# A change to a kernel

A Trainium2 kernel in raw Bass. Each change is traced through the code before it is run; then its result is given, and at the end why.

## The inputs

The reference program's inputs, by name, type and shape:

~~~text
x: float32 [32, 64, 288]
cond_1152: float32 [32, 288]
L0_cond_P: float32 [288, 64]
L0_cond_W: float32 [2016, 288]
L0_cond_b: float32 [2016]
L1_cond_W_qkv: float32 [288, 864]
L1_cond_b_qkv: float32 [864]
L1_cond_W_proj: float32 [288, 288]
L1_cond_b_proj: float32 [288]
L1_cond_W_fc1: float32 [288, 1152]
L1_cond_b_fc1: float32 [1152]
L1_cond_W_fc2: float32 [1152, 288]
L1_cond_b_fc2: float32 [288]
L1_cond_W_ada: float32 [288, 1728]
L1_cond_b_ada: float32 [1728]
~~~

## The kernel

This version passes the check below. Parts that the changes do not touch are left out, as marked.

~~~python
from contextlib import ExitStack
from math import factorial
import numpy as np
import concourse.bass as bass
from concourse import mybir
ALU = mybir.AluOpType
ACT = mybir.ActivationFunctionType
AX = mybir.AxisListType
F32 = mybir.dt.float32
B, L, C = 32, 64, 288
H, DH = 16, 18
D = 64
FF = 4 * C
KC, NK = 96, C // 96
NP = B // 2
G = 2
NG = NP // G
GT = G * 128
# ... lines 19 to 21 left out
SQUARINGS = 5
TERMS = 5
# ... lines 24 to 26 left out
C_ID = 0
C_ID2 = 128
C_M1 = C_ID2 + 64
C_M2 = C_M1 + 32
C_NGT = C_M2 + 32
C_LE = C_NGT + 64
C_LV = C_LE + 64
C_UP = C_LV + 6 * 64
# ... lines 35 to 42 stand in the diff
    c[i, C_ID + i] = 1
    c[i, C_ID2 + i % 64] = 1
    r, q = np.arange(32)[:, None], np.arange(32)[None, :]
    for p in range(4):
        top = p % 2 == 0
        c[32 * p:32 * p + 32, C_M1:C_M1 + 32] = (q > r) if top else -1.0 * (q < r)
        c[32 * p:32 * p + 32, C_M2:C_M2 + 32] = -1.0 * (q < r) if top else (q > r)
    i, j = np.arange(64)[:, None], np.arange(64)[None, :]
    c[:64, C_NGT:C_NGT + 64] = -1.0 * (i > j)
    c[:64, C_LE:C_LE + 64] = i <= j
    for level in range(6):
        s = 1 << level
        c[:64, C_LV + 64 * level:C_LV + 64 * level + 64] = ((i // s) % 2 == 0) & (j // s == i // s + 1)
    c[:64, C_UP:C_UP + 64] = j > i
# ... lines 57 to 63 stand in the diff
    with ExitStack() as ctx:
        def sb(name, shape):
            return ctx.enter_context(nc.sbuf_tensor(name, shape, F32))
        def sem(name):
            return ctx.enter_context(nc.semaphore(name))
        ps = ctx.enter_context(nc.psum_tensor("ps", [128, 8, 512], F32))
        cst = sb("cst", [128, NCONST])
# ... lines 71 to 75 left out
        wf1 = sb("wf1", [KC, NK, FF])
        wf2 = sb("wf2", [128, NF, C])
        bqs, bks = sb("bqs", [128, 4]), sb("bks", [128, 4])
        bvs, bps, bf2s = sb("bvs", [128, C]), sb("bps", [128, C]), sb("bf2s", [128, C])
        bf1s = sb("bf1s", [128, NF])
# ... lines 81 to 87 stand in the diff
        eT = sb("eT", [KC, NK, B])
        areaA = sb("areaA", [128, NK * NP * 128 + 768])
        xTs = areaA[0:KC, 0:NK * 2048].rearrange("p (k t) -> p k t", k=NK)
        hx = areaA[:, 0:NF * GT].rearrange("p (n t) -> p n t", n=NF)
        hg = areaA[:, NF * GT:2 * NF * GT].rearrange("p (n t) -> p n t", n=NF)
        hs = areaA[:, 2 * NF * GT:3 * NF * GT].rearrange("p (n t) -> p n t", n=NF)
        areaB = sb("areaB", [128, NK * 6 * C])
        wada = areaB[0:KC, :].rearrange("p (k n) -> p k n", k=NK)
        Pm = areaB[:, 0:2048].rearrange("p (r q m) -> p r q m", r=4, q=4)
        Pt = areaB[:, 2048:4096].rearrange("p (r q m) -> p r q m", r=4, q=4)
# ... lines 98 to 104 stand in the diff
        areaD = sb("areaD", [128, 2048])
        Fm = areaD[:, 0:1024].rearrange("p (n j) -> p n j", n=NP)
        Am = areaD[:, 1024:2048].rearrange("p (n j) -> p n j", n=NP)
        Vb = areaD[:, 0:G * 8 * 4 * VW].rearrange("p (g n b v) -> p g n b v", g=G, n=8, b=2)
        oN = areaD[:, 1216 + 0:1216 + G * 2 * 8 * DH].rearrange("p (g b n d) -> p g b n d", g=G, b=2, n=8)
        areaE = sb("areaE", [128, 2048])
        zT = areaE[:, 0:1024].rearrange("p (n t) -> p n t", n=NP)
        wT = areaE[:, 1024:2048].rearrange("p (n t) -> p n t", n=NP)
# ... lines 113 to 131 stand in the diff
        Z, Zt = sb("Z", [D, D]), sb("Zt", [D, D])
        Ztl = sb("Ztl", [D, 6, D])
        X, Xt = sb("X", [D, D]), sb("Xt", [D, D])
        P1, P2 = sb("P1", [D, D]), sb("P2", [D, D])
        tV = sb("tV", [D, D])
        Fq = sb("Fq", [D, 2, D])
        Us = sb("Us", [KC, NK, D])
        Ut = sb("Ut", [128, C])
        hT = sb("hT", [KC, NK, GT])
        xn = sb("xn", [128, G, C])
        st = sb("st", [128, G, 6])
        mv = sb("mv", [128, G, 2])
        ve = sb("ve", [128, G])
        held = sb("held", [1, 1])
# ... lines 146 to 152 stand in the diff
        ld_w, ld_m, ld_f = sem("ld_w"), sem("ld_m"), sem("ld_f")
        s_silu, s_exp = sem("s_silu"), sem("s_exp")
# ... lines 155 to 164 stand in the diff
        a_Q, a_q, a_K, a_k, a_V, a_v = (sem(n) for n in ("a_Q", "a_q", "a_K", "a_k", "a_V", "a_v"))
        a_S, a_mx, a_sub, a_exp, a_PT, a_pt = (sem(n) for n in ("a_S", "a_mx", "a_sub", "a_exp", "a_PT", "a_pt"))
        a_PV, a_rd, a_o, a_OT, a_ot, a_Y, a_y, a_res = (sem(n) for n in (
            "a_PV", "a_rd", "a_o", "a_OT", "a_ot", "a_Y", "a_y", "a_res"))
        s_vz = sem("s_vz")
        m_st, m_rs, m_xn, m_T, m_mod, m_hT = (sem(n) for n in ("m_st", "m_rs", "m_xn", "m_T", "m_mod", "m_hT"))
        m_F, m_sq, m_hx, m_in, m_th, m_g = (sem(n) for n in ("m_F", "m_sq", "m_hx", "m_in", "m_th", "m_g"))
        m_Y, m_y, m_res, m_out = (sem(n) for n in ("m_Y", "m_y", "m_res", "m_out"))
        out_t = out.rearrange("(n t) c -> t n c", t=128)
# ... lines 174 to 182 stand in the diff
            sp.dma_start(wada, Wada).then_inc(ld_ada, 16)
            sp.dma_start(bac[:], bada_col).then_inc(ld_ada, 16)
# ... lines 185 to 191 stand in the diff
            for b in range(2):
                for half in range(2):
                    at = 64 * b + 32 * half
                    sp.dma_start(Fm[at:at + 32], rows[b]).then_inc(ld_f, 16)
            with sp.Fori(0, NG) as u:
                sp.wait_ge(m_res, 2 * u + 2)
                sp.dma_start(out_t[:, bass.ds(G * u, G)], xs[:, bass.ds(G * u, G)]).then_inc(m_out, 16)
            sp.wait_ge(m_out, 16 * NG)
        @block.gpsimd
        def _(pool):
            for t, src in ((wq, Wq), (wk, Wk), (wv, Wv), (wp, Wp), (bqs, bq), (bks, bk), (bvs, bv), (bps, bp)):
# ... lines 203 to 213 stand in the diff
            def shift(mod, done, n, which, g):
                pool.wait_ge(mod, n)
                pool.tensor_tensor(hT[:].rearrange("p k (b t) -> p k b t", b=4),
                                   hT[:].rearrange("p k (b t) -> p k b t", b=4),
                                   adaT[:, which, :, bass.ds(4 * g, 4)].unsqueeze(3).broadcast_to([KC, NK, 4, L]),
                                   ALU.add).then_inc(done, 1)
            def residual(yready, done, n, g, gate):
                pool.wait_ge(yready, n)
                pool.tensor_tensor(tp[:], tp[:], gate[:, bass.ds(G * g, G)], ALU.mult).then_inc(done, 1)
                pool.wait_ge(done, 2 * n - 1)
                pool.tensor_tensor(xs[:, bass.ds(G * g, G)], xs[:, bass.ds(G * g, G)], tp[:], ALU.add).then_inc(done, 1)
# ... lines 225 to 250 left out
            with pool.Fori(1, NG - 1) as u:
                mstep(u, True, True)
            mstep(NG - 1, True, False)
            residual(m_y, m_res, NG, NG - 1, gate_m)
        @block.scalar
# ... lines 256 to 267 stand in the diff
                    nc.scalar.activation(kT[:, c], ps[:, 6 + c // 2, 256 * (c % 2):256 * (c % 2) + 256],
                                         ACT.Identity, bias=bks[:, c:c + 1]).then_inc(a_k, 1)
            def ot_out(n):
                act.wait_ge(a_OT, n)
                for g in range(G):
                    for q in range(2):
                        src = ps[0:72, 6 + g, :].rearrange("p (b q h t) -> p q h b t", b=2, q=2, h=2)[:, q]
                        nc.scalar.activation(oT[:, g, q].rearrange("p h (b t) -> p h b t", b=2), src,
                                             ACT.Copy).then_inc(a_ot, 1)
# ... lines 277 to 280 left out
            def pt_out(n):
                for r in range(4):
                    act.wait_ge(a_PT, 4 * n - 3 + r)
                    nc.scalar.activation(Pt[:, r].rearrange("p q m -> p (q m)"), ps[:, r, :], ACT.Copy).then_inc(a_pt, 1)
# ... lines 285 to 299 left out
            def mstep(u):
# ... lines 301 to 307 left out
                nc.scalar.activation(hs, hs, ACT.Tanh, scale=GELU_C).then_inc(m_th, 1)
# ... lines 309 to 311 left out
        def _(dve):
            v = nc.vector
            count = [0]
            def link(ins):
# ... lines 316 to 373 stand in the diff
            v.tensor_copy(Vn[:], ps[0:KC, 0, 0:NK * D].rearrange("p (k d) -> p k d", k=NK)).then_inc(s_dv, 1)
            link(v.tensor_scalar(tV[:], AT[:, 0:D], tauc[:, 0:1], None, ALU.mult))
            dve.wait_ge(s_pe, 2)
            link(v.tensor_scalar(Z[:], ps[0:D, 1, 0:D], tauc[:, 0:1], None, ALU.mult))
            link(v.tensor_tensor(Z[:], Z[:], cst[0:D, C_UP:C_UP + D], ALU.mult))
            v.tensor_tensor(Zl[:], Z[:].unsqueeze(1).broadcast_to([D, 6, D]),
                            cst[0:D, C_LV:C_LV + 384].rearrange("p (l j) -> p l j", l=6), ALU.mult).then_inc(s_dv, 1)
            dve.wait_ge(s_pe, 3)
            v.tensor_copy(Ztl[:], ps[0:D, 2, 0:384].rearrange("p (l j) -> p l j", l=6)).then_inc(s_dv, 1)
            v.tensor_tensor(X[:], i64, Zl[:, 0], ALU.subtract).then_inc(s_dv, 1)
            dve.wait_ge(s_dv, 3)
            v.tensor_tensor(Xt[:], i64, Ztl[:, 0], ALU.subtract).then_inc(s_dv, 1)
            for level in range(1, 6):
                dve.wait_ge(s_pe, 3 + 2 * level - 1)
                v.tensor_copy(P1[:], ps[0:D, 0, 0:D]).then_inc(s_dv, 1)
                v.tensor_copy(P2[:], ps[0:D, 0, D:2 * D]).then_inc(s_dv, 1)
                dve.wait_ge(s_pe, 3 + 2 * level)
                v.tensor_tensor(X[:], X[:], ps[0:D, 1, 0:D], ALU.subtract).then_inc(s_dv, 1)
                v.tensor_tensor(Xt[:], Xt[:], ps[0:D, 1, D:2 * D], ALU.subtract).then_inc(s_dv, 1)
            dve.wait_ge(s_pe, 14)
            v.tensor_copy(Fq[:, 0], ps[0:D, 2, 0:D]).then_inc(s_dv, 1)
            v.tensor_copy(Fq[:, 1], ps[0:D, 2, 0:D]).then_inc(s_dv, 1)
            dve.wait_ge(s_pe, 15)
            v.tensor_tensor(Us[:, 0], cst[0:KC, C_ID:C_ID + D], ps[0:KC, 3, 0:D], ALU.subtract).then_inc(s_dv, 1)
            v.tensor_scalar(Us[:, 1:3], ps[0:KC, 3, D:3 * D].rearrange("p (k d) -> p k d", k=2), -1.0, None,
                            ALU.mult).then_inc(s_dv, 1)
# ... lines 400 to 473 stand in the diff
            for h in range(2):
                dve.wait_ge(s_w, h + 1)
                v.tensor_scalar(wT[:, 8 * h:8 * h + 8], ps[:, 6 + h, :].rearrange("p (n t) -> p n t", n=8),
                                0.5, None, ALU.mult).then_inc(s_ws, 1)
            dve.wait_ge(ld_x, 16)
            for n in range(NP):
                dve.wait_ge(s_xr, n + 1)
                v.tensor_tensor(xs[:, n], xs[:, n], ps[:, n % 4, 0:C], ALU.add).then_inc(s_xrs, 1)
            v.memset(areaD[:, 0:G * 8 * 4 * VW], 0.0).then_inc(s_vz, 1)
# ... lines 483 to 487 left out
            dve.wait_ge(s_xrs, NP)
            def stats(stat, rstd, xnd, n, g):
                for t in range(G):
                    v.bn_stats(st[:, t], xs[:, bass.ds(G * g + t, 1)].rearrange("p a c -> p (a c)")).then_inc(stat[1], 1)
# ... lines 492 to 496 left out
                v.tensor_scalar(ve[:], mv[:, :, 1], LN_EPS, None, ALU.add).then_inc(stat[0], 1)
                dve.wait_ge(rstd, n)
                for t in range(G):
                    v.tensor_scalar(xn[:, t], xs[:, bass.ds(G * g + t, 1)].rearrange("p a c -> p (a c)"),
                                    mv[:, t, 0:1], rs[:, t:t + 1], ALU.subtract, ALU.mult).then_inc(xnd, 1)
            def scale(T, mod, n, which, g):
                dve.wait_ge(T, n)
                src = ps[0:KC, 4:6, :].rearrange("p b n -> p (b n)")[:, 0:NK * GT].rearrange(
                    "p (k b t) -> p k b t", k=NK, b=4)
                v.tensor_tensor(hT[:].rearrange("p k (b t) -> p k b t", b=4), src,
                                adaT[:, which, :, bass.ds(4 * g, 4)].unsqueeze(3).broadcast_to([KC, NK, 4, L]),
                                ALU.mult).then_inc(mod, 1)
            def q_out(n):
                dve.wait_ge(a_Q, n)
                for c in range(4):
                    v.tensor_scalar(qT[:, c], ps[:, 4 + c // 2, 256 * (c % 2):256 * (c % 2) + 256], bqs[:, c:c + 1],
                                    float(DH) ** -0.5, ALU.add, ALU.mult).then_inc(a_q, 1)
            def v_out(n):
                dve.wait_ge(a_V, n)
                for g in range(G):
                    for b in range(2):
                        at = slice(64 * b, 64 * b + 64)
                        v.tensor_tensor(
                            Vb[at, g, :, b].rearrange("p n (h v) -> p n h v", v=VW)[:, :, :, 0:DH],
                            ps[at, 6 + g, 0:C].rearrange("p (n h d) -> p n h d", n=8, h=2),
                            bvs[at, :].rearrange("p (n h d) -> p n h d", n=8, h=2), ALU.add).then_inc(a_v, 1)
            def maxima(n):
# ... lines 524 to 527 left out
                for r in range(4):
                    v.tensor_tensor(Pm[:, r].rearrange("p q (b m) -> p (q b) m", m=L), ps[:, r, :].rearrange("p (q m) -> p q m", m=L),
                                    mx[:, 8 * r:8 * r + 8].unsqueeze(2).broadcast_to([128, 8, L]),
                                    ALU.subtract).then_inc(a_sub, 1)
            def norm(n):
                for g in range(G):
                    dve.wait_ge(a_PV, 2 * n - 1 + g)
                    for h in range(2):
                        at = slice(64 * h, 64 * h + 64)
                        src = ps[at, 4 + 2 * g:6 + 2 * g, 0:304].rearrange("p q (r b v) -> p q r b v", r=4, b=2)
                        v.reciprocal(rden[at, 2 * g:2 * g + 2], src[:, :, :, :, h * VW + DH]).then_inc(a_rd, 1)
                    dve.wait_ge(a_rd, 4 * n - 2 + 2 * g)
                    for h in range(2):
                        at = slice(64 * h, 64 * h + 64)
                        for q in range(2):
                            src = ps[at, 4 + 2 * g + q, 0:304].rearrange("p (r b v) -> p r b v", r=4, b=2)
# ... lines 544 to 548 left out
            def proj_out(Y, y, res, n, bank, bias, half):
                dve.wait_ge(res, 2 * n - 2)
                for t in range(G):
                    dve.wait_ge(Y, G * n - 1 + t)
                if half is None:
                    v.tensor_tensor(tp[:], ps[:, bank:bank + 2, 0:C], bias[:].unsqueeze(1).broadcast_to([128, G, C]),
                                    ALU.add).then_inc(y, 1)
                else:
                    v.scalar_tensor_tensor(out=tp[:], in0=ps[:, bank:bank + 2, 0:C], scalar=half,
                                           in1=bias[:].unsqueeze(1).broadcast_to([128, G, C]),
                                           op0=ALU.mult, op1=ALU.add).then_inc(y, 1)
            A_ST = (a_st, dch2 := sem("a_bn"))
# ... lines 561 to 587 left out
            M_ST = (m_st, sem("m_bn"))
            stats(M_ST, m_rs, m_xn, 1, 0)
            scale(m_T, m_mod, 1, 3, 0)
            def mstep(u, prev, nxt):
# ... lines 592 to 597 left out
                v.tensor_scalar(hs[:], hs[:], GELU_A, 1.0, ALU.mult, ALU.add).then_inc(m_in, 1)
                dve.wait_ge(m_in, 2 * u + 1)
                dve.wait_ge(m_hx, 9 * u + 9)
                v.tensor_tensor(hs[:], hs[:], hx[:], ALU.mult).then_inc(m_in, 1)
# ... lines 602 to 606 left out
                v.scalar_tensor_tensor(out=hg[:], in0=hs[:], scalar=1.0, in1=hx[:], op0=ALU.add,
                                       op1=ALU.mult).then_inc(m_g, 1)
# ... lines 609 to 611 left out
            with dve.Fori(1, NG - 1) as u:
                mstep(u, True, True)
            mstep(NG - 1, True, False)
            proj_out(m_Y, m_y, m_res, NG, 6, bf2s, 0.5)
        @block.tensor
# ... lines 617 to 628 stand in the diff
                    for k in range(NK):
                        col = part * C + c * KC
                        ins = mm(ps[0:KC, 4, 32 * (NK * a + c):32 * (NK * a + c) + 32], wada[:, k, col:col + KC],
                                 sT[:, k], k == 0, k == NK - 1)
# ... lines 633 to 658 stand in the diff
            pe.wait_ge(s_dv, 1)
            for k in range(NK):
                ins = mm(ps[0:D, 1, 0:D], Vn[:, k], Vn[:, k], k == 0, k == NK - 1)
            ins.then_inc(s_pe, 1)
            pe.wait_ge(s_dv, 2)
            for level in range(6):
                ins = nc.tensor.transpose(ps[0:D, 2, D * level:D * level + D], Zl[:, level], i64)
            ins.then_inc(s_pe, 1)
            for level in range(1, 6):
                pe.wait_ge(s_dv, 5 + 4 * (level - 1))
                mm(ps[0:D, 0, 0:D], Ztl[:, level], X[:])
                mm(ps[0:D, 0, D:2 * D], Zl[:, level], Xt[:]).then_inc(s_pe, 1)
                pe.wait_ge(s_dv, 5 + 4 * (level - 1) + 2)
                mm(ps[0:D, 1, 0:D], Xt[:], P1[:])
                mm(ps[0:D, 1, D:2 * D], X[:], P2[:]).then_inc(s_pe, 1)
            pe.wait_ge(s_dv, 25)
            mm(ps[0:D, 2, 0:D], Xt[:], tV[:]).then_inc(s_pe, 1)
# ... lines 676 to 709 stand in the diff
                    for k in range(NK):
# ... lines 711 to 717 stand in the diff
                    for b in range(2):
                        at = slice(64 * b, 64 * b + 64)
                        ins = mm(ps[at, 6 + h, L * (n % 8):L * (n % 8) + L], Bm[at, n], zT[at, n])
                ins.then_inc(s_w, 1)
            for n in range(NP):
# ... lines 723 to 725 left out
                for b in range(2):
                    at = slice(64 * b, 64 * b + 64)
                    ins = mm(ps[at, n % 4, 0:C], wT[at, n], Ut[at])
                ins.then_inc(s_xr, 1)
            def turn(xnd, T, n):
                pe.wait_ge(xnd, G * n)
# ... lines 732 to 748 left out
            def scores(n):
                pe.wait_ge(a_q, 4 * n)
                pe.wait_ge(a_k, 4 * n)
                for t in range(G):
                    for q in range(2):
                        for b in range(2):
                            tok = slice(128 * t + 64 * b, 128 * t + 64 * b + 64)
                            at = 256 * t + 128 * q + 64 * b
# ... lines 757 to 865 left out
def kernel(x, cond_1152, L0_cond_P, L0_cond_W, L0_cond_b, L1_cond_W_qkv, L1_cond_b_qkv, L1_cond_W_proj,
# ... lines 867 to 871 left out
    def rep(a, n):
        return np.tile(np.asarray(a)[None], (n,) + (1,) * np.asarray(a).ndim)
# ... lines 874 to 883 left out
    fold_b = np.zeros((32, D), np.float32)
    for r in range(32):
        for c in range(D):
            if c != r:
                k = packed[r, c] if c > r else packed[32 + c, 32 + r]
                fold_w[r, c], fold_b[r, c] = Wr[k], br[k]
    Wqkv, bqkv = np.asarray(L1_cond_W_qkv), np.asarray(L1_cond_b_qkv)
    bada = np.asarray(L1_cond_b_ada).reshape(6, C)
    arrays = {
        "x": tokens,
        "xT": chunks(tokens.T),
# ... lines 895 to 904 stand in the diff
        "bk": heads(bqkv[None, C:2 * C]).reshape(4, 128).T,
        "Wv": chunks(Wqkv[:, 2 * C:]),
        "bv": rep(bqkv[2 * C:], 128),
        "Wp": np.asarray(L1_cond_W_proj).reshape(2, 4, 2, DH, C).transpose(1, 3, 0, 2, 4).reshape(72, 4, C),
        "bp": rep(L1_cond_b_proj, 128),
        "Wf1": chunks(np.asarray(L1_cond_W_fc1)),
# ... lines 911 to 926 left out
~~~

## The check

Each version is built for the chip and then run in the instruction-level simulator with its race detector on. The run must end, and the outputs must be finite and agree with the reference within bounds. A version can fail by a data race, a semaphore race, a deadlock, NaN or inf, wrong values, a read of memory that it has not written, or a refusal by the build. The simulator fills memory that was never written with NaN and refuses most reads of bytes that still belong to an earlier tile. The race detector takes semaphore waits and drains, with what follows from them, as order. Queue order serves between TensorE's matmuls and transposes, except in the row-tile case below; on another engine it does not order a compute instruction's write after an earlier compute instruction's read, whatever the distance. It also counts as data races, when nothing orders them, two engines on one PSUM bank and 32-partition quadrant, reads included; two matmuls from different row tiles of one tiling mode into one bank and quadrant; and two Pool instructions in which different Q7 cores both read or both write the same 16 partitions, the cores being counted from each operand's start partition. A wait on an engine's compute instruction covers its earlier compute instructions. Most reads of SBUF or PSUM bytes last written under another tensor's name are refused, padding included.

## Change 1, to the kernel above

~~~diff
--- before.py
+++ after.py
@@ -35,8 +35,17 @@
 C_EYE = C_UP + 64
 C_TINY = C_EYE + C
 C_HALF = C_TINY + 1
-C_ONE = C_HALF + 2
-NCONST = C_ONE + 1
+C_4I = C_HALF + 2
+C_2I = C_4I + 128
+C_N2I = C_2I + 128
+C_ONES = C_N2I + 128
+NCONST = C_ONES + B
+E_STAGES = 1 + (TERMS - 1) + 1 + SQUARINGS
+E_FIRST = 18
+QR_STEPS = 1 + 32 * 13 + 32 * 12 - 1
+FOLD_AT = 11
+def E_ACT(stage, q):
+    return 3 * (q + 1) if stage == 0 else 12 + 4 * (stage - 1) + q + 1
 def constants():
     c = np.zeros((128, NCONST), np.float32)
     i = np.arange(128)
@@ -57,7 +66,9 @@
     c[:64, C_EYE:C_EYE + C] = np.eye(64, C)
     c[:, C_TINY] = 1e-30
     c[:, C_HALF:C_HALF + 2] = -0.5
-    c[:, C_ONE] = 1
+    for at, value in ((C_4I, 4), (C_2I, 2), (C_N2I, -2)):
+        c[np.arange(128), at + np.arange(128)] = value
+    c[:, C_ONES:] = 1
     return c
 def cond_block_kernel(nc, x, xT, condT, PT_, Wfold, bfold, Wada, bada_col, bada_gate, Wq, Wk, bq, bk,
                       Wv, bv, Wp, bp, Wf1, bf1, Wf2, bf2, consts, scratch, out):
@@ -81,7 +92,7 @@
         gate_a = sb("gate_a", [128, NP, C])
         adaT = sb("adaT", [KC, 4, NK, B])
         bac = sb("bac", [KC, 4, NK])
-        bag = sb("bag", [B, 2, C])
+        bag = sb("bag", [1, 2, C])
         gates = sb("gates", [B, 2, C])
         cT = sb("cT", [KC, NK, B])
         sT = sb("sT", [KC, NK, B])
@@ -98,7 +109,7 @@
         oT = areaB[0:72, 4096:5120].rearrange("p (g q h t) -> p g q h t", g=G, q=2, h=2)
         areaC = sb("areaC", [128, NK * 2048 + 2048])
         wfold = areaC[0:KC, 0:NK * 2048].rearrange("p (k n) -> p k n", k=NK)
-        bfs = areaC[0:B, NK * 2048:NK * 2048 + 2048]
+        bfs = areaC[0:1, NK * 2048:NK * 2048 + 2048]
         gate_m = areaC[:, 0:NP * C].rearrange("p (n c) -> p n c", n=NP)
         XY = areaC[:, NP * C:NP * C + 2048].rearrange("p (n s j) -> p n s j", n=NP, s=2)
         Bm = areaC[:, NP * C + 2048:NP * C + 3072].rearrange("p (n j) -> p n j", n=NP)
@@ -113,19 +124,16 @@
         qT = areaE[:, 0:1024].rearrange("p (c t) -> p c t", c=4)
         kT = areaE[:, 1024:2048].rearrange("p (c t) -> p c t", c=4)
         vB = areaD[0:B, :]
-        sel = areaE[0:B, :]
         Ft = areaE[:, 0:1024].rearrange("p (n j) -> p n j", n=NP)
         cI = areaE[:, 1024:1664].rearrange("p (k s j) -> p k s j", k=TERMS, s=2)
         Zl = areaE[0:D, 1664:2048].rearrange("p (l j) -> p l j", l=6)
-        AT_ = sb("AT_", [128, C])
-        AT = AT_[0:D, :]
-        scr = sb("scr", [D, C])
-        selj = sb("selj", [128, D])
+        AT = sb("AT", [D, C])
+        tp = sb("tp", [128, G, C])
+        bc = tp[0:D, 0]
+        scr = tp[0:D, 1]
         TAU = sb("TAU", [D, D])
-        q_G_, q_al, q_m = sb("q_G_", [128, 1]), sb("q_al", [D, 1]), sb("q_m", [D, 1])
-        q_sq, q_sg, q_nb = sb("q_sq", [D, 1]), sb("q_sg", [D, 1]), sb("q_nb", [D, 1])
-        q_w, q_den, q_rd = sb("q_w", [D, 1]), sb("q_den", [D, 1]), sb("q_rd", [D, 1])
-        q_G = q_G_[0:D, :]
+        q_G, q_m, q_sg, q_se = (sb(n, [D, 1]) for n in ("q_G", "q_m", "q_sg", "q_se"))
+        q_sq, q_nb, q_w, q_den = (sb(n, [D, 1]) for n in ("q_sq", "q_nb", "q_w", "q_den"))
         q_t1, q_cf = sb("q_t1", [D, 1]), sb("q_cf", [D, 1])
         tauc = sb("tauc", [D, 1])
         Vn = sb("Vn", [KC, NK, D])
@@ -146,7 +154,6 @@
         rs = sb("rs", [128, G])
         mx = sb("mx", [128, 32])
         rden = sb("rden", [128, 4, 4, 2])
-        tp = sb("tp", [128, G, C])
         ident = cst[:, C_ID:C_ID + 128]
         i64 = cst[0:D, C_ID:C_ID + D]
         ld_c, ld_v, ld_ada, ld_q, ld_x, ld_xt = (sem(n) for n in ("ld_c", "ld_v", "ld_ada", "ld_q", "ld_x", "ld_xt"))
@@ -155,10 +162,10 @@
         s_vps, s_vsb, s_bounce = sem("s_vps"), sem("s_vsb"), sem("s_bounce")
         s_ada, s_adas, s_gps, s_gsb = sem("s_ada"), sem("s_adas"), sem("s_gps"), sem("s_gsb")
         s_gbc, s_gbs = sem("s_gbc"), sem("s_gbs")
-        s_zero = sem("s_zero")
-        s_sel, s_bc, q_dve, s_sig, q_act = (sem(n) for n in ("s_sel", "s_bc", "q_dve", "s_sig", "q_act"))
+        q_ch, q_sig, q_act = sem("q_ch"), sem("q_sig"), sem("q_act")
+        s_b1, s_ft, s_mk, s_ci, e_h, e_sum = (sem(n) for n in ("s_b1", "s_ft", "s_mk", "s_ci", "e_h", "e_sum"))
         s_pe, s_dv = sem("s_pe"), sem("s_dv")
-        s_am, e_pe, e_dv = sem("s_am"), sem("e_pe"), sem("e_dv")
+        s_am, e_pe, e_act = sem("s_am"), sem("e_pe"), sem("e_act")
         s_z, s_zs, s_w, s_ws, s_xr, s_xrs = (sem(n) for n in ("s_z", "s_zs", "s_w", "s_ws", "s_xr", "s_xrs"))
         dch = sem("dch")
         a_st, a_rs, a_xn, a_T, a_mod, a_hT = (sem(n) for n in ("a_st", "a_rs", "a_xn", "a_T", "a_mod", "a_hT"))
@@ -174,9 +181,9 @@
         block = ctx.enter_context(nc.Block())
         @block.sync
         def _(sp):
+            sp.dma_start(AT[:], PT_).then_inc(ld_q, 16)
+            sp.dma_start(cst[:], consts).then_inc(ld_q, 16)
             sp.dma_start(cT[:], condT).then_inc(ld_c, 16)
-            sp.dma_start(AT, PT_).then_inc(ld_q, 16)
-            sp.dma_start(cst[:], consts).then_inc(ld_q, 16)
             for h in range(2):
                 sp.dma_start(wfold[:, :, 1024 * h:1024 * h + 1024], Wfold[:, :, 1024 * h:1024 * h + 1024]).then_inc(ld_v, 16)
             sp.dma_start(bfs, bfold).then_inc(ld_v, 16)
@@ -185,7 +192,7 @@
             sp.dma_start(bag[:], bada_gate).then_inc(ld_ada, 16)
             sp.dma_start(xTs, xT).then_inc(ld_xt, 16)
             sp.dma_start(xs[:], x.rearrange("(n t) c -> t n c", t=128)).then_inc(ld_x, 16)
-            sp.wait_ge(s_vsb, 1)
+            sp.wait_ge(s_vsb, 4)
             sp.dma_start(scratch, vB).then_inc(s_bounce, 16)
             sp.wait_ge(s_bounce, 16)
             rows = scratch.rearrange("(n b) (r j) -> b r n j", b=2, j=D)
@@ -203,11 +210,37 @@
                 pool.dma_start(t[:], src).then_inc(ld_w, 16)
             for t, src in ((wf1, Wf1), (wf2, Wf2), (bf1s, bf1), (bf2s, bf2)):
                 pool.dma_start(t[:], src).then_inc(ld_m, 16)
+            pool.wait_ge(ld_ada, 48)
+            for a in (1, 3):
+                pool.tensor_scalar(bac[:, a], bac[:, a], 1.0, None, ALU.add).then_inc(s_b1, 1)
             pool.wait_ge(ld_q, 32)
-            with pool.Fori(0, D) as j:
-                pool.wait_ge(s_bc, j)
-                pool.wait_ge(s_sig, j)
-                pool.tensor_copy(selj[0:D], cst[0:D, bass.ds(C_ID + j, 1)].to_broadcast([D, D])).then_inc(s_sel, 1)
+            pool.wait_ge(ld_f, 64)
+            m1 = cst[:, C_M1:C_M1 + 32].unsqueeze(1).broadcast_to([128, NP, 32])
+            m2 = cst[:, C_M2:C_M2 + 32].unsqueeze(1).broadcast_to([128, NP, 32])
+            t1, t2 = XY[:, :, 0, 0:32], XY[:, :, 1, 0:32]
+            pool.tensor_tensor(t1, Fm[:, :, 0:32], m1, ALU.mult).then_inc(s_mk, 1)
+            pool.wait_ge(s_ft, 1)
+            pool.tensor_tensor(t2, Ft[:, :, 0:32], m2, ALU.mult).then_inc(s_mk, 1)
+            pool.wait_ge(s_mk, 2)
+            for b in range(2):
+                top, low = slice(64 * b, 64 * b + 32), slice(64 * b + 32, 64 * b + 64)
+                pool.tensor_tensor(Am[top, :, 0:32], t1[top], t2[top], ALU.add).then_inc(s_am, 1)
+                pool.tensor_copy(Am[top, :, 32:64], Fm[top, :, 32:64]).then_inc(s_am, 1)
+                pool.tensor_scalar(Am[low, :, 0:32], Ft[low, :, 32:64], -1.0, None, ALU.mult).then_inc(s_am, 1)
+                pool.tensor_tensor(Am[low, :, 32:64], t1[low], t2[low], ALU.add).then_inc(s_am, 1)
+            for k in range(TERMS):
+                for s in range(2):
+                    coef = float((-1) ** k / factorial(2 * k + s))
+                    pool.tensor_scalar(cI[:, k, s], cst[:, C_ID2:C_ID2 + D], coef, None, ALU.mult).then_inc(s_ci, 1)
+            pool.wait_ge(s_ci, 2 * TERMS)
+            for q in range(4):
+                pool.wait_ge(e_act, 3 * q + 3)
+                pool.tensor_tensor(XY[:, 4 * q:4 * q + 4], XY[:, 4 * q:4 * q + 4],
+                                   cI[:, TERMS - 1].unsqueeze(1).broadcast_to([128, 4, 2, D]), ALU.add).then_inc(e_h, 1)
+            for q in range(4):
+                pool.wait_ge(e_act, E_ACT(E_STAGES - 1, q))
+                pool.tensor_tensor(Bm[:, 4 * q:4 * q + 4], XY[:, 4 * q:4 * q + 4, 0], XY[:, 4 * q:4 * q + 4, 1],
+                                   ALU.add).then_inc(e_sum, 1)
             def rstd(stat, done, n):
                 pool.wait_ge(stat, n)
                 pool.tensor_tensor(rs[:], ve[:], cst[:, C_HALF:C_HALF + G], ALU.pow).then_inc(done, 1)
@@ -256,12 +289,58 @@
         def _(act):
             act.wait_ge(ld_c, 16)
             nc.scalar.activation(eT[:], cT[:], ACT.Exp, scale=-1.0).then_inc(s_exp, 1)
+            def skew_out(n):
+                act.wait_ge(s_vps, n + 1)
+                nc.scalar.activation(vB[:, 512 * n:512 * n + 512], ps[0:B, n, :], ACT.Copy,
+                                     scale=1.0 / (1 << SQUARINGS)).then_inc(s_vsb, 1)
+            def ada_out(a):
+                if a == 0:
+                    act.wait_ge(s_ada, 1)
+                    act.wait_ge(s_b1, 2)
+                for k in range(NK):
+                    at = 32 * (NK * a + k)
+                    nc.scalar.activation(adaT[:, a, k], ps[0:KC, 4, at:at + 32], ACT.Identity,
+                                         bias=bac[:, a, k:k + 1]).then_inc(s_adas, 1)
+            def gates_out():
+                act.wait_ge(s_gps, 1)
+                nc.scalar.activation(gates[:], ps[0:B, 5:7, 0:C], ACT.Copy).then_inc(s_gsb, 1)
+            def gate_out(n):
+                act.wait_ge(s_gbc, n + 1)
+                nc.scalar.activation((gate_a if n < NP else gate_m)[:, n % NP], ps[:, 4 + n % 4, 0:C],
+                                     ACT.Copy).then_inc(s_gbs, 1)
+            def exp_out(stage, q):
+                act.wait_ge(e_pe, 4 * stage + q + 1)
+                src = ps[:, q, :].rearrange("p (n s j) -> p n s j", n=4, s=2)
+                quarter = slice(4 * q, 4 * q + 4)
+                if stage == 0:
+                    src = ps[:, q, 0:4 * D].rearrange("p (n j) -> p n j", n=4)
+                    nc.scalar.activation(Bm[:, quarter], src, ACT.Copy).then_inc(e_act, 1)
+                    for s in range(2):
+                        coef = float((-1) ** TERMS / factorial(2 * TERMS + s))
+                        nc.scalar.activation(XY[:, quarter, s], src, ACT.Copy, scale=coef).then_inc(e_act, 1)
+                elif stage == TERMS - 1:
+                    nc.scalar.activation(XY[:, quarter], src, ACT.Copy, scale=2.0).then_inc(e_act, 1)
+                elif stage == TERMS:
+                    src = ps[:, q, 0:4 * D].rearrange("p (n j) -> p n j", n=4)
+                    nc.scalar.activation(XY[:, quarter, 1], src, ACT.Copy, scale=-1.0).then_inc(e_act, 1)
+                else:
+                    nc.scalar.activation(XY[:, quarter], src, ACT.Copy).then_inc(e_act, 1)
             act.wait_ge(ld_q, 32)
-            with act.Fori(0, D) as j:
-                act.wait_ge(s_sig, j + 1)
-                act.wait_ge(q_dve, 13 * j)
-                nc.scalar.activation(q_sq[:], ps[0:D, 7, 0:1], ACT.Sqrt, scale=4.0).then_inc(q_act, 1)
-                nc.scalar.activation(q_sg[:], ps[0:D, 7, 0:1], ACT.Identity, bias=cst[0:D, C_TINY:C_TINY + 1]).then_inc(q_act, 1)
+            for j in range(D):
+                act.wait_ge(q_sig, j + 1)
+                rows = slice(0, D) if j < 32 else slice(32, D)
+                nc.scalar.activation(q_sq[rows], q_sg[rows], ACT.Sqrt, scale=4.0).then_inc(q_act, 1)
+                if 3 <= j < 7:
+                    skew_out(j - 3)
+                if 7 <= j < 11:
+                    ada_out(j - 7)
+                if j == 9:
+                    gates_out()
+                if 10 <= j < 26:
+                    gate_out(2 * (j - 10))
+                    gate_out(2 * (j - 10) + 1)
+                if j >= E_FIRST and j < E_FIRST + 4 * E_STAGES:
+                    exp_out((j - E_FIRST) // 4, (j - E_FIRST) % 4)
             def k_out(n):
                 act.wait_ge(a_K, n)
                 for c in range(4):
@@ -316,58 +395,57 @@
                 count[0] += 1
                 ins.then_inc(dch, 1)
                 dve.wait_ge(dch, count[0])
-            for t in (AT_, selj, q_G_):
-                v.memset(t[D:128, :], 0.0).then_inc(s_zero, 1)
             dve.wait_ge(s_exp, 1)
             link(v.tensor_scalar(eT[:], eT[:], 1.0, None, ALU.add))
             link(v.reciprocal(eT[:], eT[:]))
             v.tensor_tensor(sT[:], eT[:], cT[:], ALU.mult).then_inc(s_silu, 1)
-            dve.wait_ge(s_vps, 1)
-            dve.wait_ge(ld_v, 48)
-            v.tensor_tensor(vB, ps[0:B, 0:4, :].rearrange("p b n -> p (b n)"), bfs, ALU.add).then_inc(s_vsb, 1)
-            dve.wait_ge(s_ada, 1)
-            dve.wait_ge(ld_ada, 48)
-            link(v.tensor_tensor(adaT[:], ps[0:KC, 4, 0:384].rearrange("p (a k b) -> p a k b", a=4, k=NK),
-                                 bac[:].unsqueeze(3).broadcast_to([KC, 4, NK, B]), ALU.add))
-            v.tensor_scalar(adaT[:, 1], adaT[:, 1], 1.0, None, ALU.add).then_inc(s_adas, 1)
-            v.tensor_scalar(adaT[:, 3], adaT[:, 3], 1.0, None, ALU.add).then_inc(s_adas, 1)
+            steps = [0]
+            def qr(ins):
+                steps[0] += 1
+                ins.then_inc(q_ch, 1)
+                return steps[0]
+            v.memset(TAU[:], 0.0).then_inc(q_ch, 1)
+            steps[0] = 1
             dve.wait_ge(ld_q, 32)
-            v.tensor_copy(sel.rearrange("p (b t) -> p b t", t=L),
-                          cst[0:B, C_ID:C_ID + B].unsqueeze(2).broadcast_to([B, B, L])).then_inc(s_gsb, 1)
-            dve.wait_ge(s_gps, 1)
-            v.tensor_tensor(gates[:], ps[0:B, 5:7, 0:C], bag[:], ALU.add).then_inc(s_gsb, 1)
-            for n in range(2 * NP):
-                dve.wait_ge(s_gbc, n + 1)
-                v.tensor_copy((gate_a if n < NP else gate_m)[:, n % NP], ps[:, n % 4, 0:C]).then_inc(s_gbs, 1)
-            dve.wait_ge(ld_q, 32)
-            with dve.Fori(0, D) as j:
-                bc = ps[0:D, 6, 0:C]
-                bj = ps[0:D, 6, bass.ds(j, 1)]
-                aj = AT[:, bass.ds(j, 1)]
-                dve.wait_ge(s_bc, j + 1)
-                v.tensor_tensor_reduce(out=scr[:], in0=AT, in1=bc, scale=1.0, scalar=0.0, op0=ALU.mult,
-                                       op1=ALU.add, accum_out=q_G).then_inc(q_dve, 1)
-                v.tensor_scalar(q_al[:], bj, 1.0, None, ALU.mult).then_inc(q_dve, 1)
-                v.tensor_scalar(q_m[:], bj, 0.0, -0.5, ALU.is_ge, ALU.add).then_inc(q_dve, 1)
-                dve.wait_ge(q_dve, 13 * j + 3)
-                v.tensor_scalar(bj, bj, 0.0, None, ALU.mult).then_inc(q_dve, 1)
-                dve.wait_ge(q_act, 2 * j + 1)
-                v.tensor_scalar(q_nb[:], q_m[:], q_sq[:, 0:1], None, ALU.mult).then_inc(q_dve, 1)
-                dve.wait_ge(q_dve, 13 * j + 5)
-                v.tensor_scalar(q_w[:], aj, q_nb[:, 0:1], q_G[:, 0:1], ALU.mult, ALU.add).then_inc(q_dve, 1)
-                dve.wait_ge(q_act, 2 * j + 2)
-                v.tensor_scalar(q_den[:], q_al[:], q_nb[:, 0:1], q_sg[:, 0:1], ALU.mult, ALU.add).then_inc(q_dve, 1)
-                dve.wait_ge(q_dve, 13 * j + 7)
-                v.reciprocal(q_rd[:], q_den[:]).then_inc(q_dve, 1)
-                v.tensor_scalar(q_t1[:], cst[0:D, bass.ds(C_ID + j, 1)], q_nb[:, 0:1], None, ALU.mult).then_inc(q_dve, 1)
-                dve.wait_ge(q_dve, 13 * j + 9)
-                v.tensor_scalar(aj, aj, cst[0:D, bass.ds(C_LE + j, 1)], q_t1[:, 0:1], ALU.mult, ALU.add).then_inc(q_dve, 1)
-                v.tensor_scalar(q_cf[:], q_w[:], q_rd[:, 0:1], cst[0:D, bass.ds(C_NGT + j, 1)], ALU.mult, ALU.mult).then_inc(q_dve, 1)
-                dve.wait_ge(q_dve, 13 * j + 11)
-                v.scalar_tensor_tensor(out=AT, in0=bc, scalar=q_cf[:, 0:1], in1=AT, op0=ALU.mult,
-                                       op1=ALU.add).then_inc(q_dve, 1)
-                v.tensor_scalar(TAU[:, bass.ds(j, 1)], q_rd[:], 1.0, None, ALU.mult).then_inc(q_dve, 1)
-            dve.wait_ge(q_dve, 13 * D)
+            updated = 1
+            for j in range(D):
+                rows = slice(0, D) if j < 32 else slice(32, D)
+                a, tail = AT[rows], bc[rows]
+                dve.wait_ge(q_ch, updated)
+                for at in ((0, 32) if j < 32 else (32,)):
+                    src = slice(32 * (j // 32), 32 * (j // 32) + 32)
+                    n = qr(v.stream_shuffle(bc[at:at + 32, j:C], AT[src, j:C], [j % 32] * 32))
+                dve.wait_ge(q_ch, n)
+                qr_sq = v.tensor_tensor_reduce(out=scr[rows, j:C], in0=tail[:, j:C], in1=tail[:, j:C], scale=1.0, scalar=0.0,
+                                               op0=ALU.mult, op1=ALU.add, accum_out=q_sg[rows])
+                qr_sq.then_inc(q_sig, 1)
+                dve.wait_ge(q_sig, j + 1)
+                dots = qr(v.tensor_tensor_reduce(out=scr[rows, j:C], in0=a[:, j:C], in1=tail[:, j:C], scale=1.0, scalar=0.0,
+                                                 op0=ALU.mult, op1=ALU.add, accum_out=q_G[rows]))
+                qr(v.tensor_scalar(q_se[rows], q_sg[rows], 1e-30, None, ALU.max))
+                half = qr(v.tensor_scalar(q_m[rows], tail[:, j:j + 1], 0.0, -0.5, ALU.is_ge, ALU.add))
+                dve.wait_ge(q_ch, half)
+                dve.wait_ge(q_act, j + 1)
+                n = qr(v.tensor_scalar(q_nb[rows], q_m[rows], q_sq[rows, 0:1], None, ALU.mult))
+                dve.wait_ge(q_ch, n)
+                n = qr(v.tensor_scalar(q_den[rows], tail[:, j:j + 1], q_nb[rows, 0:1], q_se[rows, 0:1], ALU.mult, ALU.add))
+                w = qr(v.tensor_scalar(q_w[rows], a[:, j:j + 1], q_nb[rows, 0:1], q_G[rows, 0:1], ALU.mult, ALU.add))
+                dve.wait_ge(q_ch, n)
+                n = qr(v.reciprocal(TAU[rows, j:j + 1], q_den[rows]))
+                t1 = qr(v.tensor_scalar(q_t1[rows], cst[rows, C_ID + j:C_ID + j + 1], q_nb[rows, 0:1], None, ALU.mult))
+                dve.wait_ge(q_ch, n)
+                n = qr(v.tensor_scalar(q_cf[rows], q_w[rows], TAU[rows, j:j + 1], cst[rows, C_NGT + j:C_NGT + j + 1],
+                                       ALU.mult, ALU.mult))
+                qr(v.tensor_scalar(a[:, j:j + 1], a[:, j:j + 1], cst[rows, C_LE + j:C_LE + j + 1], q_t1[rows, 0:1],
+                                   ALU.mult, ALU.add))
+                if j < D - 1:
+                    dve.wait_ge(q_ch, n)
+                    updated = qr(v.scalar_tensor_tensor(out=a[:, j + 1:C], in0=tail[:, j + 1:C], scalar=q_cf[rows, 0:1],
+                                                        in1=a[:, j + 1:C], op0=ALU.mult, op1=ALU.add))
+                if j == FOLD_AT:
+                    dve.wait_ge(ld_f, 64)
+                    v.transpose(Ft.rearrange("p n j -> p (n j)"), Fm.rearrange("p n j -> p (n j)")).then_inc(s_ft, 1)
+            dve.wait_ge(q_ch, steps[0])
             link(v.tensor_tensor_reduce(out=scr[:, 0:D], in0=TAU[:], in1=i64, scale=1.0, scalar=0.0, op0=ALU.mult,
                                         op1=ALU.add, accum_out=tauc[:]))
             dve.wait_ge(s_pe, 1)
@@ -400,74 +478,6 @@
             v.tensor_scalar(Ut[:], ps[:, 4, 0:C], -1.0, None, ALU.mult).then_inc(s_dv, 1)
             dve.wait_ge(s_dv, 30)
             v.tensor_tensor(Ut[:, 0:D], Ut[:, 0:D], cst[:, C_ID2:C_ID2 + D], ALU.add).then_inc(s_dv, 1)
-            for k in range(TERMS):
-                for s in range(2):
-                    coef = float((-1) ** k / factorial(2 * k + s))
-                    v.tensor_scalar(cI[:, k, s], cst[:, C_ID2:C_ID2 + D], coef, None, ALU.mult).then_inc(e_dv, 1)
-            dve.wait_ge(ld_f, 64)
-            scaled = 1.0 / (1 << SQUARINGS)
-            link(v.tensor_scalar(Fm[:], Fm[:], scaled, None, ALU.mult))
-            link(v.transpose(Ft.rearrange("p n j -> p (n j)"), Fm.rearrange("p n j -> p (n j)")))
-            m1 = cst[:, C_M1:C_M1 + 32].unsqueeze(1).broadcast_to([128, NP, 32])
-            m2 = cst[:, C_M2:C_M2 + 32].unsqueeze(1).broadcast_to([128, NP, 32])
-            link(v.tensor_tensor(XY[:, :, 0, 0:32], Fm[:, :, 0:32], m1, ALU.mult))
-            link(v.tensor_tensor(XY[:, :, 1, 0:32], Ft[:, :, 0:32], m2, ALU.mult))
-            link(v.tensor_tensor(XY[:, :, 0, 32:64], XY[:, :, 0, 0:32], XY[:, :, 1, 0:32], ALU.add))
-            for b in range(2):
-                top, low = slice(64 * b, 64 * b + 32), slice(64 * b + 32, 64 * b + 64)
-                v.tensor_copy(Am[top, :, 0:32], XY[top, :, 0, 32:64]).then_inc(s_am, 1)
-                v.tensor_copy(Am[top, :, 32:64], Fm[top, :, 32:64]).then_inc(s_am, 1)
-                v.tensor_scalar(Am[low, :, 0:32], Ft[low, :, 32:64], -1.0, None, ALU.mult).then_inc(s_am, 1)
-                v.tensor_copy(Am[low, :, 32:64], XY[low, :, 0, 32:64]).then_inc(s_am, 1)
-            dve.wait_ge(s_am, 8)
-            base = 2 * TERMS
-            hv = lambda t, h: t[:, 8 * h:8 * h + 8]
-            pb = lambda h: ps[:, 2 * h:2 * h + 2, :].rearrange("p b n -> p (b n)")
-            for h in range(2):
-                dve.wait_ge(e_pe, h + 1)
-                v.tensor_copy(hv(Bm, h), pb(h)[:, 0:512].rearrange("p (n j) -> p n j", n=8)).then_inc(e_dv, 1)
-                dve.wait_ge(e_dv, base + 4 * h + 1)
-                for s in range(2):
-                    k = TERMS
-                    coef = float((-1) ** k / factorial(2 * k + s))
-                    v.tensor_scalar(hv(XY, h)[:, :, s], hv(Bm, h), coef, None, ALU.mult).then_inc(e_dv, 1)
-                dve.wait_ge(e_dv, base + 4 * h + 3)
-                v.tensor_tensor(hv(XY, h), hv(XY, h), cI[:, TERMS - 1].unsqueeze(1).broadcast_to([128, 8, 2, D]),
-                                ALU.add).then_inc(e_dv, 1)
-            base += 8
-            n_pe = 2
-            for k in range(TERMS - 2, 0, -1):
-                for h in range(2):
-                    n_pe += 1
-                    dve.wait_ge(e_pe, n_pe)
-                    v.tensor_tensor(hv(XY, h), pb(h).rearrange("p (n s j) -> p n s j", n=8, s=2),
-                                    cI[:, k].unsqueeze(1).broadcast_to([128, 8, 2, D]), ALU.add).then_inc(e_dv, 1)
-            base += 2 * (TERMS - 2)
-            for h in range(2):
-                n_pe += 1
-                dve.wait_ge(e_pe, n_pe)
-                v.tensor_scalar(hv(XY, h), pb(h).rearrange("p (n s j) -> p n s j", n=8, s=2), 2.0, None,
-                                ALU.mult).then_inc(e_dv, 1)
-            base += 2
-            for h in range(2):
-                n_pe += 1
-                dve.wait_ge(e_pe, n_pe)
-                v.scalar_tensor_tensor(out=hv(XY, h)[:, :, 1], in0=hv(Am, h), scalar=2.0,
-                                       in1=pb(h)[:, 0:512].rearrange("p (n j) -> p n j", n=8),
-                                       op0=ALU.mult, op1=ALU.subtract).then_inc(e_dv, 1)
-            base += 2
-            for k in range(SQUARINGS):
-                for h in range(2):
-                    n_pe += 1
-                    dve.wait_ge(e_pe, n_pe)
-                    p4 = pb(h).rearrange("p (n s j) -> p n s j", n=8, s=2)
-                    for s in range(2):
-                        v.scalar_tensor_tensor(out=hv(XY, h)[:, :, s], in0=hv(XY, h)[:, :, s],
-                                               scalar=4.0 if s == 0 else 2.0, in1=p4[:, :, s],
-                                               op0=ALU.mult, op1=ALU.add).then_inc(e_dv, 1)
-            base += 4 * SQUARINGS
-            dve.wait_ge(e_dv, base)
-            v.tensor_tensor(Bm[:], XY[:, :, 0], XY[:, :, 1], ALU.add).then_inc(e_dv, 1)
             for h in range(2):
                 dve.wait_ge(s_z, h + 1)
                 v.tensor_copy(zT[:, 8 * h:8 * h + 8], ps[:, 4 + h, :].rearrange("p (n t) -> p n t", n=8)).then_inc(s_zs, 1)
@@ -617,12 +627,14 @@
         def _(pe):
             def mm(out_, lhsT, rhs, first=True, last=True):
                 return nc.tensor.matmul(out_, lhsT, rhs, start=first, stop=last)
+            ones = cst[0:1, C_ONES:C_ONES + B]
+            pe.wait_ge(ld_q, 32)
             pe.wait_ge(s_silu, 1)
             pe.wait_ge(ld_v, 48)
             for n in range(4):
                 for k in range(NK):
-                    ins = mm(ps[0:B, n, :], sT[:, k], wfold[:, k, 512 * n:512 * n + 512], k == 0, k == NK - 1)
-            ins.then_inc(s_vps, 1)
+                    mm(ps[0:B, n, :], sT[:, k], wfold[:, k, 512 * n:512 * n + 512], k == 0, False)
+                mm(ps[0:B, n, :], ones, bfs[:, 512 * n:512 * n + 512], False, True).then_inc(s_vps, 1)
             pe.wait_ge(ld_ada, 48)
             for a, part in enumerate((0, 1, 3, 4)):
                 for c in range(NK):
@@ -633,26 +645,57 @@
             ins.then_inc(s_ada, 1)
             for n, part in enumerate((2, 5)):
                 for k in range(NK):
-                    ins = mm(ps[0:B, 5 + n, 0:C], sT[:, k], wada[:, k, part * C:part * C + C], k == 0, k == NK - 1)
+                    mm(ps[0:B, 5 + n, 0:C], sT[:, k], wada[:, k, part * C:part * C + C], k == 0, False)
+                ins = mm(ps[0:B, 5 + n, 0:C], ones, bag[:, n], False, True)
             ins.then_inc(s_gps, 1)
-            pe.wait_ge(s_gsb, 2)
-            pe.wait_ge(s_vsb, 1)
-            pe.wait_ge(ld_q, 32)
+            pe.wait_ge(s_gsb, 1)
+            pe.wait_ge(s_adas, 4 * NK)
             for n in range(2 * NP):
                 if n >= 4:
                     pe.wait_ge(s_gbs, n - 3)
                 p = n % NP
-                mm(ps[:, n % 4, 0:C], sel[:, 128 * p:128 * p + 128], gates[:, n // NP]).then_inc(s_gbc, 1)
-            pe.wait_ge(s_zero, 3)
-            with pe.Fori(0, D) as j:
-                pe.wait_ge(s_sel, j + 1)
-                pe.wait_ge(q_dve, 13 * j)
-                mm(ps[0:D, 6, 0:C], selj[:], AT_[:]).then_inc(s_bc, 1)
-                pe.wait_ge(q_dve, 13 * j + 1)
-                pe.wait_ge(q_act, 2 * j)
-                mm(ps[0:D, 7, 0:1], selj[:], q_G_[:]).then_inc(s_sig, 1)
-            pe.wait_ge(q_dve, 13 * D)
+                for b in range(2):
+                    one = cst[0:B, C_ID + 2 * p + b:C_ID + 2 * p + b + 1].broadcast_to([B, L])
+                    ins = mm(ps[64 * b:64 * b + 64, 4 + n % 4, 0:C], one, gates[:, n // NP])
+                ins.then_inc(s_gbc, 1)
+            def product(left, right, width, q, added):
+                for lhs, rhs, out_ in added:
+                    nc.tensor.matmul(out_, lhs, rhs, start=rhs is added[0][1], stop=False, skip_group_check=True)
+                for n in range(4):
+                    for b in range(2):
+                        at = slice(64 * b, 64 * b + 64)
+                        ins = nc.tensor.matmul(ps[at, q, width * n:width * n + width], left[at, 4 * q + n],
+                                               right[at, 4 * q + n], start=not added and n == 0, stop=True,
+                                               skip_group_check=True)
+                ins.then_inc(e_pe, 1)
+            pe.wait_ge(s_am, 8)
+            pe.wait_ge(s_vsb, 4)
+            for stage in range(E_STAGES):
+                for q in range(4):
+                    bank = ps[:, q, :].rearrange("p (n s j) -> p n s j", n=4, s=2)
+                    mine = slice(4 * q, 4 * q + 4)
+                    if stage == 0:
+                        product(Am, Am, D, q, [])
+                        continue
+                    if stage == 1:
+                        pe.wait_ge(e_h, q + 1)
+                    else:
+                        pe.wait_ge(e_act, E_ACT(stage - 1, q))
+                    if stage < TERMS:
+                        k = TERMS - 1 - stage
+                        added = [] if k == 0 else [
+                            (ident, cI[:, k].unsqueeze(1).broadcast_to([128, 4, 2, D]), bank)]
+                        product(Bm, XY, 2 * D, q, added)
+                    elif stage == TERMS:
+                        product(Am, XY[:, :, 1], D, q,
+                                [(cst[:, C_N2I:C_N2I + 128], Am[:, mine], ps[:, q, 0:4 * D].rearrange("p (n j) -> p n j", n=4))])
+                    else:
+                        product(XY[:, :, 0], XY, 2 * D, q,
+                                [(cst[:, C_4I:C_4I + 128], XY[:, mine, 0], bank[:, :, 0]),
+                                 (cst[:, C_2I:C_2I + 128], XY[:, mine, 1], bank[:, :, 1])])
+            pe.wait_ge(q_ch, QR_STEPS)
             pe.wait_ge(s_gbs, 2 * NP)
+            pe.wait_ge(e_act, E_ACT(E_STAGES - 1, 3))
             for k in range(NK):
                 ins = nc.tensor.transpose(ps[0:KC, 0, D * k:D * k + D], AT[:, KC * k:KC * k + KC], i64)
             ins.then_inc(s_pe, 1)
@@ -676,34 +719,7 @@
             pe.wait_ge(s_dv, 27)
             for k in range(NK):
                 mm(ps[0:KC, 3, D * k:D * k + D], AT[:, KC * k:KC * k + KC], Fq[:, 0])
-            mm(ps[:, 4, 0:C], Fq[:].rearrange("p a b -> p (a b)"), AT).then_inc(s_pe, 1)
-            def products(left, right, width, h):
-                for n in range(8):
-                    for b in range(2):
-                        at = slice(64 * b, 64 * b + 64)
-                        o = ps[at, 2 * h + n * width // 512, n * width % 512:n * width % 512 + width]
-                        ins = mm(o, left[at, 8 * h + n], right[at, 8 * h + n])
-                ins.then_inc(e_pe, 1)
-            done = 2 * TERMS
-            pe.wait_ge(s_am, 8)
-            pe.wait_ge(s_dv, 31)
-            for h in range(2):
-                products(Am, Am, D, h)
-            for k in range(TERMS - 2, -1, -1):
-                for h in range(2):
-                    pe.wait_ge(e_dv, done + (4 * h + 4 if k == TERMS - 2 else h + 1))
-                    products(Bm, XY, 2 * D, h)
-                done += 8 if k == TERMS - 2 else 2
-            for h in range(2):
-                pe.wait_ge(e_dv, done + h + 1)
-                products(Am, XY[:, :, 1], D, h)
-            done += 2
-            for k in range(SQUARINGS):
-                for h in range(2):
-                    pe.wait_ge(e_dv, done + (h + 1 if k == 0 else 2 * h + 2))
-                    products(XY[:, :, 0], XY, 2 * D, h)
-                done += 2 if k == 0 else 4
-            done += 4
+            mm(ps[:, 4, 0:C], Fq[:].rearrange("p a b -> p (a b)"), AT[:]).then_inc(s_pe, 1)
             pe.wait_ge(ld_xt, 16)
             for h in range(2):
                 for b in range(2):
@@ -711,7 +727,7 @@
                         rhs = xTs[:, k].rearrange("p (n b t) -> p b n t", b=2, t=L)[:, b, 8 * h:8 * h + 8]
                         ins = mm(ps[64 * b:64 * b + 64, 4 + h, :], Us[:, k], rhs, k == 0, k == NK - 1)
                 ins.then_inc(s_z, 1)
-            pe.wait_ge(e_dv, done + 1)
+            pe.wait_ge(e_sum, 4)
             for h in range(2):
                 pe.wait_ge(s_zs, h + 1)
                 for n in range(8 * h, 8 * h + 8):
@@ -895,10 +911,10 @@
         "condT": chunks(np.asarray(cond_1152).T),
         "PT": np.asarray(L0_cond_P).T,
         "Wfold": chunks(fold_w.reshape(2048, C).T),
-        "bfold": rep(fold_b.reshape(2048), B),
+        "bfold": fold_b.reshape(1, 2048),
         "Wada": chunks(np.asarray(L1_cond_W_ada)),
         "bada_col": bada[[0, 1, 3, 4]].reshape(4, NK, KC).transpose(2, 0, 1),
-        "bada_gate": rep(bada[[2, 5]], B),
+        "bada_gate": bada[[2, 5]][None],
         "Wq": chunks(heads(Wqkv[:, 0:C])),
         "Wk": chunks(heads(Wqkv[:, C:2 * C])),
         "bq": heads(bqkv[None, 0:C]).reshape(4, 128).T,
~~~

### Trace

1. The hunks in order.
   - Constants: C_4I, C_2I, C_N2I, C_ONES; E_STAGES, E_FIRST, QR_STEPS, FOLD_AT, E_ACT.
   - `bag` and `bfs` shrink to one partition; `sel`, `selj` and `q_rd` go; `AT` becomes [64, 288]; `bc` and `scr` become views of `tp`, whose allocation moves up.
   - Semaphores: q_ch, q_sig, s_b1, s_ft, s_mk, s_ci, e_h, e_sum, e_act replace s_zero, s_sel, s_bc, q_dve, s_sig, e_dv.
   - SP: loads are reordered, and the wait becomes s_vsb 4.
   - Pool: takes the +1 on `bac`, the build of `Am`, `cI`, the first Horner add and the final sum.
   - Activation: takes the evacuations of skew (banks 0-3), ada (bank 4), gates (5, 6), gate broadcasts (4-7) and the exponential (0-3), interleaved into an unrolled loop of 64 Sqrts.
   - Vector: unrolled QR with `stream_shuffle`; transposes `Fm` at j = 11; exponential code removed.
   - Tensor: biases by K = 1 matmuls, gates by broadcast weights, exponential before the T-factor code.
   - Host: bias shapes.

2. Constants. E_STAGES = 1 + 4 + 1 + 5 = 11, so there are 44 (stage, quarter) pairs, placed at j = 18 to 61, which fits in 64. QR steps: for j < 32 two shuffles, dots, se, half, nb, den, w, reciprocal, t1, cf, column and update make 13; for j ≥ 32 there are 12; the last trip lacks its update. With the memset, 1 + 416 + 384 - 1 = 800 = QR_STEPS. The count agrees.

3. Skew path. Tensor fills bank n with three K = 96 matmuls and one K = 1 matmul of `ones` (1s from C_ONES, after `pe.wait_ge(ld_q, 32)`) with `bfs` (after ld_v 48). s_vps rises once a bank, and `skew_out(n)` waits n + 1, so Activation and Tensor are in different banks. The scale 1/32 moves from `Fm` into this copy. SP waits for all four copies before the bounce. `Fm` overwrites `vB` only after s_bounce 16. This closes.

4. Ada and gates. `ada_out` waits s_ada 1 and s_b1 2; Pool's +1 on columns 1 and 3 follows ld_ada 48. Tensor waits s_gsb 1 and s_adas 12 before it reuses banks 4-7, so both readers are done. The two broadcast matmuls for b = 0 and 1 take K = 32 rows at partition 0 and write different column halves, hence one row tile and different quadrants. Closed.

5. Gate loop, by hand. Tensor: `if n >= 4: pe.wait_ge(s_gbs, n - 3)`. n = 0 to 3 go freely, n = 4 needs 1, n = 21 needs 18, n = 22 needs 19, n = 31 needs 28. The only printed incrementer is `gate_out`, called on Activation as `gate_out(2 * (j - 10))` and `gate_out(2 * (j - 10) + 1)` for 10 ≤ j < 26. After j = 10 s_gbs is 2, after j = 17 it is 16, after j = 18 it is 18, and only at j = 25 does it reach 32.

6. Does anything on Activation between those calls need work that Tensor does after the gate loop? At j = 18 the lines run `gate_out(16)`, `gate_out(17)`, then `if j >= E_FIRST and j < E_FIRST + 4 * E_STAGES: exp_out(0, 0)`. That begins `act.wait_ge(e_pe, 4 * stage + q + 1)`, which is e_pe ≥ 1. e_pe is raised only in `product`, and the first `product(Am, Am, D, 0, [])` stands in Tensor's program after the whole loop `for n in range(2 * NP)`.

7. State there: Activation has made 18 gate copies and waits for e_pe 1. Tensor issues n = 19, 20 and 21 (needs 16, 17, 18) and stops at n = 22 on s_gbs ≥ 19. The nineteenth increment is `gate_out(18)`, which Activation reaches only at j = 19, after the blocked `exp_out`. Neither can pass its wait. Each engine runs one in-order stream, and the Trainium skill gives ScalarE's queue as strict FIFO. It allows Tensor only to pull weight loads ahead of matmuls, not to skip a wait. Vector then completes its j = 18 trip, since the Sqrt of j = 18 precedes the gate copies, and stops at j = 19 on `dve.wait_ge(q_act, j + 1)`, which is 20. The cycle does not depend on timing.

8. Could the hang be preceded by another stop? Pool and `Fm`: s_ft is raised at j = 11 after ld_f 64, which needs s_vsb 4 from j = 3 to 6 on Activation. That is reachable, and Am's eight increments follow, so `pe.wait_ge(s_am, 8)` could pass had Tensor got there.

9. QR dependencies. `dve.wait_ge(q_ch, updated)` at each j covers every earlier read of `bc`, `scr` and the small columns. The Sqrt's `q_sg` and `q_sq` are held by q_sig and q_act. One edge is thin: t1 writes `q_t1` just after the reciprocal, `dve.wait_ge(q_ch, n)` takes n from the reciprocal, cf is issued, and then the column update reads `q_t1`. Is that read unordered? No wait covers t1, but one Vector instruction lies between. The Trainium skill reports that one intervening Vector operation removes the stale read, and the check's stated refusal of queue order concerns a write after a read. A race report here is possible but not shown. `q_w` to cf is covered, as w precedes the reciprocal that is waited for.

10. Operands. `stream_shuffle` moves 32 partitions at a time, `bc[32:64]` from `AT[0:32]` for j < 32, with a constant mask of j % 32. Inputs of the two-input Vector operations start in the same quadrant (`rows` begins at 0 or 32 for all). Pool's inputs and outputs are all SBUF. The stationary operand with a zero step is an ordinary element step along the partition. No refusal is shown.

11. Exponential arithmetic, for completeness. Stage 5 gives -(-2 Am + Am·XY1) = 2 Am - Am·XY1, as before. The squarings add 4I·X and 2I·Y in PSUM, `start` on the first only, the two added groups filling disjoint columns. The values agree.

12. Weighing. The t1 edge at j = 0 is a possible race with an intervening instruction in its favour. The wait cycle of steps 5 to 7 is met on every schedule: e_pe 1 lies behind s_gbs 28, while Activation cannot raise s_gbs above 18 before e_pe 1. The forecast is a hang at j = 18.

Verdict before the run: it deadlocks (chance of passing: 3 in 100).

### Result

The version failed with a data race.

~~~text
RaceCondition: Single-core race (core 0)
READ(q_t1) without proper synchronization with prior op WRITE(q_t1) which is DVE instruction #17, but this READ is only synchronized with DVE instructions through #16.
Prior Instruction I-760 : DVE TensorScalarPtr out=[dt.float32@q_t1_set:[[1, 64], [1, 1]]] in=[dt.float32@cst_set:[[1539, 64], [1, 1]], dt.float32@q_nb_set:[[1, 64], [1, 1]]] op0=AluOpType.mult reverse0=False op1=AluOpType.bypass reverse1=False apply_transpose=False is_tensor_scalar_addr=False is_scalar_tensor_tensor=False is_tensor_tensor_scan=False negate_second_output=False  update:S[q_ch]++1
Current Instruction I-763 : DVE TensorScalarPtr out=[dt.float32@AT_set:[[288, 64], [1, 1]]] in=[dt.float32@AT_set:[[288, 64], [1, 1]], dt.float32@cst_set+320:[[1539, 64], [1, 1]], dt.float32@q_t1_set:[[1, 64], [1, 1]]] op0=AluOpType.mult reverse0=False op1=AluOpType.add reverse1=False apply_transpose=False is_tensor_scalar_addr=False is_scalar_tensor_tensor=False is_tensor_tensor_scan=False negate_second_output=False  update:S[q_ch]++1
~~~

## Trying a fix

Step 9 found it: instruction #17 is t1's write of `q_t1`, I-763 the column update; `dve.wait_ge(q_ch, n)` reaches only #16, the reciprocal. The wait must take t1. Also mended: steps 5 to 7's deadlock, Tensor's dropped `s_dv` 31 wait, Pool's unordered `Am` and `cI` writes.

~~~diff
--- before.py
+++ after.py
@@ -229,4 +229,5 @@
                 pool.tensor_scalar(Am[low, :, 0:32], Ft[low, :, 32:64], -1.0, None, ALU.mult).then_inc(s_am, 1)
                 pool.tensor_tensor(Am[low, :, 32:64], t1[low], t2[low], ALU.add).then_inc(s_am, 1)
+            pool.wait_ge(s_am, 8)
             for k in range(TERMS):
                 for s in range(2):
@@ -337,7 +338,7 @@
                 if j == 9:
                     gates_out()
-                if 10 <= j < 26:
-                    gate_out(2 * (j - 10))
-                    gate_out(2 * (j - 10) + 1)
+                if 10 <= j < 18:
+                    for n in range(4 * (j - 10), 4 * (j - 10) + 4):
+                        gate_out(n)
                 if j >= E_FIRST and j < E_FIRST + 4 * E_STAGES:
                     exp_out((j - E_FIRST) // 4, (j - E_FIRST) % 4)
@@ -434,5 +435,5 @@
                 n = qr(v.reciprocal(TAU[rows, j:j + 1], q_den[rows]))
                 t1 = qr(v.tensor_scalar(q_t1[rows], cst[rows, C_ID + j:C_ID + j + 1], q_nb[rows, 0:1], None, ALU.mult))
-                dve.wait_ge(q_ch, n)
+                dve.wait_ge(q_ch, t1)
                 n = qr(v.tensor_scalar(q_cf[rows], q_w[rows], TAU[rows, j:j + 1], cst[rows, C_NGT + j:C_NGT + j + 1],
                                        ALU.mult, ALU.mult))
@@ -721,4 +722,5 @@
                 mm(ps[0:KC, 3, D * k:D * k + D], AT[:, KC * k:KC * k + KC], Fq[:, 0])
             mm(ps[:, 4, 0:C], Fq[:].rearrange("p a b -> p (a b)"), AT[:]).then_inc(s_pe, 1)
+            pe.wait_ge(s_dv, 31)
             pe.wait_ge(ld_xt, 16)
             for h in range(2):
~~~

Waiting for t1 also covers the reciprocal, and QR_STEPS stays 800. Four gate copies a trip give s_gbs 32 by j = 17, before `exp_out(0, 0)`. The `s_dv` wait protects `Us` and bank 4; the `s_am` wait separates Pool's offset partition slices from full-height writes. None of these waits closes a cycle. A further hidden fault, perhaps in the K = 1 accumulation or values, remains the main risk. Chance of passing: 77 in 100.

The patched version passed the check.

The run confirms that no reported fault remains; the patched version was not run on a chip. Raising the wait (at j = 0, from 10 to 11) cures the `q_t1` pair, at the cost that cf, which does not read `q_t1`, now also waits for t1. Four gate copies a trip bunch the interleaving that the change spread over j = 10 to 25. No run tested the gate, `s_am` or `s_dv` hunks alone, so the need for each rests on the code.

## Why change 1 failed

The deciding rule is the check's: semaphore waits and drains give order, and queue order on Vector does not make a read follow a write. Before the change the column update came after `dve.wait_ge(q_dve, 13 * j + 9)`, and t1 was the ninth increment of its trip. The change kept that position but took its count from the instruction before t1.

On a chip, cf lies between the two. The Trainium skill's Vector page measured that one intervening operation removes this stale read, so this pair is likely the checker's objection only. The same page says AWS's compiler wants a semaphore for a same-engine read after write.

The trace in hindsight. Step 9 found the exact pair and wrote "No wait covers t1", then let it go as "possible but not shown". It set a chip measurement, one intervening operation, against a check whose text, off TensorE, accepts only semaphore waits and drains. It also misread the clause on a write after an earlier read as if it excused a read after a write. Counting q_ch as 10 against 11 would have made the race certain.

Step 12 then ranked the hang first. Yet the race lies at j = 0 and the wait cycle at j = 18, so the race is met first on any schedule.

The cycle of steps 5 to 7 holds by count, though no run showed it.

Step 10 placed Pool's operands in SBUF but never counted the Q7 cores of the `Am` slices, which for `low` start at partitions 32 and 96 and for the second `top` at 64, against the `cI` writes that follow and start at 0. No step noticed that `pe.wait_ge(s_dv, 31)` went out with the old exponential block, although the products that read `Us` and write bank 4 still needed it.

To carry over. When a Vector chain is reordered around partial waits, compare each operand's producer count with the value waited for. To forecast the check, judge a read after write on one engine other than Tensor by the checker's rule, not by a chip measurement, and rank faults by the order in which the run would report them. When a block moves away, look for later code that relied on its waits.
